# Squaring step of the routed-expert tiles moved from the scalar to the vector engine, with new tile spacing beside the dense experts

A Trainium2 kernel in raw Bass, reviewed for correctness before it was run.

## The reference

~~~python
import numpy as np
import jax
import jax.numpy as jnp
def _softmax(x, axis=-1):
    return jax.nn.softmax(x, axis=axis)
def _gelu(x):
    return jax.nn.gelu(x, approximate=True)
def _silu(x):
    return jax.nn.silu(x)
def _sigmoid(x):
    return jax.nn.sigmoid(x)
def _layernorm(x, axis=-1, eps=1e-05):
    m = jnp.mean(x, axis=axis, keepdims=True)
    v = jnp.var(x, axis=axis, keepdims=True)
    return (x - m) / jnp.sqrt(v + eps)
def _scatter_add(tgt, idx, src, axis=0):
    return tgt.at[idx].add(src)
def _segment_sum(src, seg, n):
    return jax.ops.segment_sum(src, seg, n)
kernel_name = 'mk_hybrid_d1_jaxref_r8_972ff3'
def setup_inputs(seed: int=0):
    np.random.seed(seed)
    _w = jnp.asarray
    def _L0_attn_a_setup():
        import jax, jax.numpy as jnp
        import numpy as np
        INV_SQRT2 = 0.7071067811865476
        def _haar_wavedec(x, level):
            details = []
            a = x
            for _ in range(level):
                e, o = (a[:, :, 0::2, :], a[:, :, 1::2, :])
                details.append((e - o) * INV_SQRT2)
                a = (e + o) * INV_SQRT2
            return [a] + details[::-1]
        def _haar_idwt_step(a, d):
            e = (a + d) * INV_SQRT2
            o = (a - d) * INV_SQRT2
            B, H, Lh, Dh = a.shape
            return jnp.stack([e, o], axis=3).reshape(B, H, 2 * Lh, Dh)
        key = jax.random.key(seed)
        ks = jax.random.split(key, 6)
        B, L, D, H, M = (8, 512, 128, 16, 3)
        Dh = D // H
        return {'query': jax.random.normal(ks[0], (B, L, D), jnp.float32), 'W_qkv': jax.random.normal(ks[1], (3 * D, D), jnp.float32) * 0.02, 'b_qkv': jnp.zeros((3 * D,), jnp.float32), 'W_out': jax.random.normal(ks[2], (D, D), jnp.float32) * 0.02, 'b_out': jnp.zeros((D,), jnp.float32), 'weight_q': jax.random.normal(ks[3], (H, M, Dh), jnp.float32), 'weight_v': jax.random.normal(ks[4], (H, M, Dh), jnp.float32)}
    _L0_attn_a_in = _L0_attn_a_setup()
    def _L0_attn_b_setup():
        import jax, jax.numpy as jnp
        import numpy as np
        D_MODEL = 128
        N_HEADS = 16
        WINDOW = 128
        TOPK_RATIO = 0.25
        N_GLOBAL = 64
        B, N = (2, 256)
        key = jax.random.key(seed)
        ks = jax.random.split(key, 8)
        s = 0.02
        return {'x': jax.random.normal(ks[0], (B, N, D_MODEL), jnp.float32), 'Wq': jax.random.normal(ks[1], (D_MODEL, D_MODEL), jnp.float32) * s, 'bq': jnp.zeros((D_MODEL,), jnp.float32), 'Wk': jax.random.normal(ks[2], (D_MODEL, D_MODEL), jnp.float32) * s, 'bk': jnp.zeros((D_MODEL,), jnp.float32), 'Wv': jax.random.normal(ks[3], (D_MODEL, D_MODEL), jnp.float32) * s, 'bv': jnp.zeros((D_MODEL,), jnp.float32), 'Wo': jax.random.normal(ks[4], (D_MODEL, D_MODEL), jnp.float32) * s, 'bo': jnp.zeros((D_MODEL,), jnp.float32), 'Ws': jax.random.normal(ks[5], (N_HEADS, D_MODEL), jnp.float32) * s, 'bs': jnp.zeros((N_HEADS,), jnp.float32)}
    _L0_attn_b_in = _L0_attn_b_setup()
    def _L0_ffn_setup():
        import jax, jax.numpy as jnp
        import numpy as np
        TOP_K = 2
        key = jax.random.key(seed)
        kx, kg, k1, k2 = jax.random.split(key, 4)
        B, T, D, E, H = (4, 128, 128, 8, 256)
        x = jax.random.normal(kx, (B, T, D), dtype=jnp.float32)
        Wg = jax.random.normal(kg, (D, E), dtype=jnp.float32) * 0.02
        W1 = jax.random.normal(k1, (E, D, H), dtype=jnp.float32) * 0.02
        W2 = jax.random.normal(k2, (E, H, D), dtype=jnp.float32) * 0.02
        return {'x': x, 'Wg': Wg, 'W1': W1, 'W2': W2}
    _L0_ffn_in = _L0_ffn_setup()
    _d = {'L0_attn_a_query': _L0_attn_a_in['query'], 'L0_attn_a_W_qkv': _L0_attn_a_in['W_qkv'], 'L0_attn_a_b_qkv': _L0_attn_a_in['b_qkv'], 'L0_attn_a_W_out': _L0_attn_a_in['W_out'], 'L0_attn_a_b_out': _L0_attn_a_in['b_out'], 'L0_attn_a_weight_q': _L0_attn_a_in['weight_q'], 'L0_attn_a_weight_v': _L0_attn_a_in['weight_v'], 'L0_attn_b_Wq': _L0_attn_b_in['Wq'], 'L0_attn_b_bq': _L0_attn_b_in['bq'], 'L0_attn_b_Wk': _L0_attn_b_in['Wk'], 'L0_attn_b_bk': _L0_attn_b_in['bk'], 'L0_attn_b_Wv': _L0_attn_b_in['Wv'], 'L0_attn_b_bv': _L0_attn_b_in['bv'], 'L0_attn_b_Wo': _L0_attn_b_in['Wo'], 'L0_attn_b_bo': _L0_attn_b_in['bo'], 'L0_attn_b_Ws': _L0_attn_b_in['Ws'], 'L0_attn_b_bs': _L0_attn_b_in['bs'], 'L0_ffn_Wg': _L0_ffn_in['Wg'], 'L0_ffn_W1': _L0_ffn_in['W1'], 'L0_ffn_W2': _L0_ffn_in['W2']}
    _x0 = _d['L0_attn_a_query']
    _d['L0_attn_a_query'] = jax.random.normal(jax.random.fold_in(jax.random.key(seed), 1), (4, 512, 128), dtype=_x0.dtype)
    del _x0
    return _d
def reference(L0_attn_a_query, L0_attn_a_W_qkv, L0_attn_a_b_qkv, L0_attn_a_W_out, L0_attn_a_b_out, L0_attn_a_weight_q, L0_attn_a_weight_v, L0_attn_b_Wq, L0_attn_b_bq, L0_attn_b_Wk, L0_attn_b_bk, L0_attn_b_Wv, L0_attn_b_bv, L0_attn_b_Wo, L0_attn_b_bo, L0_attn_b_Ws, L0_attn_b_bs, L0_ffn_Wg, L0_ffn_W1, L0_ffn_W2):
    def _L0_attn_a_ref(query, W_qkv, b_qkv, W_out, b_out, weight_q, weight_v):
        import jax, jax.numpy as jnp
        import numpy as np
        INV_SQRT2 = 0.7071067811865476
        def _haar_wavedec(x, level):
            details = []
            a = x
            for _ in range(level):
                e, o = (a[:, :, 0::2, :], a[:, :, 1::2, :])
                details.append((e - o) * INV_SQRT2)
                a = (e + o) * INV_SQRT2
            return [a] + details[::-1]
        def _haar_idwt_step(a, d):
            e = (a + d) * INV_SQRT2
            o = (a - d) * INV_SQRT2
            B, H, Lh, Dh = a.shape
            return jnp.stack([e, o], axis=3).reshape(B, H, 2 * Lh, Dh)
        B, L, D = query.shape
        H, M, Dh = weight_q.shape
        qkv = query @ W_qkv.T + b_qkv
        q = qkv[..., :D].reshape(B, L, H, Dh).transpose(0, 2, 1, 3)
        v = qkv[..., 2 * D:].reshape(B, L, H, Dh).transpose(0, 2, 1, 3)
        cq = _haar_wavedec(q, M)
        cv = _haar_wavedec(v, M)
        prod = []
        for j in range(M):
            wq = weight_q[None, :, j, None, :]
            wv = weight_v[None, :, j, None, :]
            prod.append(cq[j] * wq * (cv[j] * wv))
        prod.append(cq[M] * cv[M])
        a = prod[0]
        for d in prod[1:]:
            a = _haar_idwt_step(a, d)
        out = a.transpose(0, 2, 1, 3).reshape(B, L, D)
        return out @ W_out.T + b_out
    def _L0_attn_b_ref(x, Wq, bq, Wk, bk, Wv, bv, Wo, bo, Ws, bs):
        import jax, jax.numpy as jnp
        import numpy as np
        D_MODEL = 128
        N_HEADS = 16
        WINDOW = 128
        TOPK_RATIO = 0.25
        N_GLOBAL = 64
        B, N = (2, 256)
        Bx, Nx, C = x.shape
        H, D = (N_HEADS, C // N_HEADS)
        scale = 1.0 / jnp.sqrt(jnp.asarray(D, x.dtype))
        def heads(t):
            return t.reshape(Bx, Nx, H, D).transpose(0, 2, 1, 3)
        q = heads(x @ Wq.T + bq)
        k = heads(x @ Wk.T + bk)
        v = heads(x @ Wv.T + bv)
        attn = jnp.einsum('bhnd,bhmd->bhnm', q, k) * scale
        idx = jnp.arange(Nx)
        band = jnp.abs(idx[:, None] - idx[None, :]) <= WINDOW
        attn = jnp.where(band[None, None], attn, -jnp.inf)
        local_out = jnp.einsum('bhnm,bhmd->bhnd', jax.nn.softmax(attn, axis=-1), v)
        k_tokens = max(int(Nx * TOPK_RATIO), 1)
        scores = (x @ Ws.T + bs).transpose(0, 2, 1)
        top_idx = jax.lax.top_k(scores, k_tokens)[1]
        gather = lambda t: jnp.take_along_axis(t, top_idx[..., None], axis=2)
        k_t, v_t = (gather(k), gather(v))
        attn_t = jnp.einsum('bhnd,bhkd->bhnk', q, k_t) * scale
        topk_out = jnp.einsum('bhnk,bhkd->bhnd', jax.nn.softmax(attn_t, axis=-1), v_t)
        k_g, v_g = (k[:, :, :N_GLOBAL], v[:, :, :N_GLOBAL])
        attn_g = jnp.einsum('bhnd,bhgd->bhng', q, k_g) * scale
        global_out = jnp.einsum('bhng,bhgd->bhnd', jax.nn.softmax(attn_g, axis=-1), v_g)
        out = (local_out + topk_out + global_out) / 3.0
        out = out.transpose(0, 2, 1, 3).reshape(Bx, Nx, C)
        return out @ Wo.T + bo
    def _L0_ffn_ref(x, Wg, W1, W2):
        import jax, jax.numpy as jnp
        import numpy as np
        TOP_K = 2
        B, T, D = x.shape
        E = W1.shape[0]
        logits = jnp.einsum('btd,de->bte', x, Wg)
        probs = jax.nn.softmax(logits, axis=-1)
        top_w, top_i = jax.lax.top_k(probs, TOP_K)
        top_w = top_w / (jnp.sum(top_w, axis=-1, keepdims=True) + 1e-08)
        N = B * T
        oh = jax.nn.one_hot(top_i.reshape(N, TOP_K), E, dtype=x.dtype)
        combine = jnp.sum(oh * top_w.reshape(N, TOP_K)[..., None], axis=1)
        xt = x.reshape(N, D)
        h = jnp.einsum('td,edh->teh', xt, W1)
        h = jnp.square(jax.nn.relu(h))
        y = jnp.einsum('teh,ehd->ted', h, W2)
        out = jnp.einsum('te,ted->td', combine, y)
        return out.reshape(B, T, D)
    x = L0_attn_a_query
    x = x + _L0_attn_a_ref(_layernorm(x, axis=-1), L0_attn_a_W_qkv, L0_attn_a_b_qkv, L0_attn_a_W_out, L0_attn_a_b_out, L0_attn_a_weight_q, L0_attn_a_weight_v)
    x = x + _L0_ffn_ref(_layernorm(x, axis=-1), L0_ffn_Wg, L0_ffn_W1, L0_ffn_W2)
    x = x + _L0_attn_b_ref(_layernorm(x, axis=-1), L0_attn_b_Wq, L0_attn_b_bq, L0_attn_b_Wk, L0_attn_b_bk, L0_attn_b_Wv, L0_attn_b_bv, L0_attn_b_Wo, L0_attn_b_bo, L0_attn_b_Ws, L0_attn_b_bs)
    x = x + _L0_ffn_ref(_layernorm(x, axis=-1), L0_ffn_Wg, L0_ffn_W1, L0_ffn_W2)
    return x
_drawn_inputs = setup_inputs
def setup_inputs(seed=0):
    import zlib
    import numpy as np
    out = dict(_drawn_inputs(seed))
    spreads = {'L0_attn_a_b_qkv': (0.0, 0.436),
     'L0_attn_a_b_out': (0.0, 0.427),
     'L0_attn_b_bq': (0.0, 2.0),
     'L0_attn_b_bk': (0.0, 2.0),
     'L0_attn_b_bv': (0.0, 1.777),
     'L0_attn_b_bo': (0.0, 0.403),
     'L0_attn_b_bs': (0.0, 0.1)}
    factors = {'L0_attn_a_W_qkv': 3.551,
     'L0_attn_a_weight_q': 4.004,
     'L0_attn_a_weight_v': 3.992,
     'L0_attn_b_Wq': 23.223,
     'L0_attn_b_Wk': 24.367,
     'L0_attn_b_Wv': 8.0,
     'L0_attn_b_Ws': 64.0,
     'L0_ffn_Wg': 8.0,
     'L0_ffn_W1': 8.0,
     'L0_ffn_W2': 8.0}
    for name, (base, spread) in spreads.items():
        noise = np.random.default_rng([zlib.crc32(name.encode()), seed]).standard_normal(out[name].shape)
        drawn = base * np.exp(spread * noise) if base else spread * noise
        out[name] = jnp.asarray(drawn.astype(out[name].dtype))
    for name, factor in factors.items():
        out[name] = (out[name] * factor).astype(out[name].dtype)
    return out
~~~

## The kernel before

This version passed the check below.

Parts that the change does not touch are left out, as marked.

~~~python
from contextlib import ExitStack
import concourse.bass as bass
from concourse import mybir
F32 = mybir.dt.float32
F16 = mybir.dt.float16
BF16 = mybir.dt.bfloat16
ALU = mybir.AluOpType
ACT = mybir.ActivationFunctionType
AX_X = mybir.AxisListType.X
P = 128
B, L, D = 4, 512, 128
T = L // P
H, DH = 16, 8
GROUPS, HG = 4, 4
E, HID = 8, 256
HALVES = HID // P
N_GLOBAL = 64
K_TOP = L // 4
ROUNDS = K_TOP // 8
SLOT = 32
LN_EPS = 1e-5
SCALE = float(1.0 / (DH ** 0.5))
KW = L + N_GLOBAL + K_TOP
KG0, KS0 = L, L + N_GLOBAL
TAKEN = -3.0e38
OFF = -1.0e30
SHIFT = 24
LOCAL, GLOBAL, TOP = range(3)
BANDS = [(0, 16, 0), (16, 32, 1), (32, 64, 2), (64, 128, None)]
UNITS_Q = HG * (T + 2)
UNITS = HG * T + HG + HG // 2
ROWS = T + 2
LEAD = 8
PT_RING = 8
SCORE_RING = 3
PART = DH + 1
NG = B * GROUPS
# ... lines 38 to 51 left out
def scored(u):
    return min(NG * UNITS_Q, UNITS_Q + LEAD + (u + 1) * UNITS_Q // UNITS)
def scored_beside(g, u):
    return range(scored(g * UNITS + u - 1), scored(g * UNITS + u))
def row_unit(u):
    return min(u // HG, T + 1), u - HG * min(u // HG, T + 1)
def row_of(unit):
    g, u = divmod(unit, UNITS)
    return g * ROWS + min(u // HG, T + 1)
QK_AT, NORM_AT, KV_AT, AGAIN_AT = 0, 9, 13, 20
PAIR = 2
ROWS_SEL = PAIR * SLOT
SCORES_AT = (2, 3)
FIRST_ROUNDS = {(2, 4): 1, (2, 5): 1, (2, 6): 2, (3, 0): 2, (3, 1): 2, (3, 2): 2, (3, 3): 2, (3, 4): 1, (3, 5): 2, (3, 6): 1}
FIRST_SCORES = {(3, 4): range(0, 3), (3, 5): range(3, 6), (3, 6): range(6, 9), (3, 7): range(9, 12)}
ZERO_AT = {(0, 3): (1, 0), (0, 4): (1, 1), (0, 7): (1, 2), (1, 0): (1, 3), (1, 3): (2, 0), (1, 4): (2, 1), (1, 7): (2, 2),
           (2, 0): (2, 3), (2, 4): (0, 0), (2, 6): (0, 1), (2, 7): (0, 2), (3, 0): (0, 3)}
MORE_ROUNDS = {(g, u) for g in range(5) for u in range(1, 22, 3)} - {(4, 13), (4, 16), (4, 19)}
WAVE = 3
JT = WAVE * T
NT = (2 * JT * P + E * (P - 1)) // P
REGION = JT * P
SLOTS = E * REGION + P
ROW_W = D + 2
UNUSED = 4096
IN_RING, Y_RING = 8, 4
DENSE = (B - WAVE) * E
TILES_AHEAD = (3, 2, 3, 3)
TILES_BESIDE = (4, 4, 4, 4, 4, 0, 0, 0)
GATE_PARTS = 6
TAILS = {(4, 16): (0, 0), (5, 16): (0, 1), (6, 16): (0, 2), (7, 16): (0, 3),
         (8, 16): (1, 0), (9, 16): (1, 1), (10, 16): (1, 2), (11, 16): (1, 3),
         (12, 16): (2, 0), (12, 18): (2, 1), (13, 7): (2, 2), (13, 16): (2, 3)}
NORMS = {(6, 6): 0, (10, 6): 1, (13, 5): 2}
EXPS = {(7, 18): 0, (11, 18): 1, (13, 18): 2}
GATES = {(7, 19): (0, 0), (7, 21): (0, 1), (8, 1): (0, 2), (8, 3): (0, 3), (8, 5): (0, 4), (8, 6): (0, 5),
         (11, 19): (1, 0), (11, 21): (1, 1), (12, 1): (1, 2), (12, 3): (1, 3), (12, 5): (1, 4), (12, 6): (1, 5),
         (13, 19): (2, 0), (13, 21): (2, 1), (14, 1): (2, 2), (14, 3): (2, 3), (14, 5): (2, 4), (14, 6): (2, 5)}
ROUTES = {(8, 7): 0, (12, 7): 1, (14, 6): 2}
SLOTS_AT = {(8, 8): 0, (12, 8): 1, (14, 7): 2}
TABLE_STEPS = {(14, 11): 0, (14, 14): 1, (14, 17): 2}
SCATTERS = {9: (0, range(0, 4)), 10: (0, range(4, 8)), 13: (1, range(0, 8)), 14: (2, range(0, 8))}
SEL_GROUP, SEL_AT, POS_AT = 5, 7, 11
def shared_bank_uses():
    order = [("qk", 0), ("qk", 1), ("kv", 0), ("again", 0), ("kv", 1)]
    for g in range(NG):
        at = {NORM_AT: ("norm", g - 1)} if g else {}
        if g + 2 < NG:
            at[QK_AT], at[KV_AT] = ("qk", g + 2), ("kv", g + 2)
        if g + 1 < NG:
            at[AGAIN_AT] = ("again", g + 1)
        if g == SEL_GROUP:
            at[SEL_AT], at[POS_AT] = ("sel",), ("pos",)
        for u in range(UNITS):
            if (g, u) in TAILS:
                at[u] = ("tail", *TAILS[g, u])
            if (g, u) in ROUTES:
# ... lines 109 to 118 left out
def tiles_beside(m, half):
    first = sum(TILES_AHEAD) + sum(TILES_BESIDE[:m])
    middle, last = first + (TILES_BESIDE[m] + 1) // 2, first + TILES_BESIDE[m]
    return range(first, middle) if half == 0 else range(middle, last)
def slot_count(slot):
    return len(range(slot, NT, Y_RING))
def build(nc, x, w_qv, w_out, haar, haar_inv, chan, rows, w_gate, w1, w2, w_qkv, w_s, w_o,
          ident, band_q, band_k, tri, iota, tie, kshift, out):
    ctx = ExitStack()
    with ctx:
        def sb(name, shape, dt=F32):
            return ctx.enter_context(nc.sbuf_tensor(name, shape, dt))
        def sem(name):
            return ctx.enter_context(nc.semaphore(name))
        WQV = sb("WQV", [P, 2 * D])
        WOUT = sb("WOUT", [P, D])
        HAAR = sb("HAAR", [P, P])
        HINV = sb("HINV", [P, P])
        CHAN = sb("CHAN", [P, 10])
        ROW = sb("ROW", [P, 5 * D])
        WG = sb("WG", [P, E])
# ... lines 140 to 142 left out
        WQKV = sb("WQKV", [P, 3 * D])
        WS = sb("WS", [P, SLOT])
        WO = sb("WO", [P, D])
        IDENT = sb("IDENT", [P, P])
        BANDQ = sb("BANDQ", [P, 3 * P])
        BANDK = sb("BANDK", [P, 2, P], BF16)
        POS = sb("POS", [P, T, P])
# ... lines 150 to 152 left out
        IDB = sb("IDB", [P, P], BF16)
        IDH = sb("IDH", [P, P], F16)
        TRI = sb("TRI", [P, 2, P], BF16)
        IOTA = sb("IOTA", [P, P], BF16)
        TIE = sb("TIE", [P, E, E])
        KSH = sb("KSH", [P, 3])
        WPROD = sb("WPROD", [P, 3])
        BQV = sb("BQV", [P, 2])
        HALF = sb("HALF", [P, T])
        ZERO = sb("ZERO", [P, 1])
        X = sb("X", [P, B * T, D])
        XNT_ALL = sb("XNT_ALL", [P, B * L])
        COMB = sb("COMB", [P, B * T, E])
        QKV = sb("QKV", [P, B * T, 3 * D])
        VG = sb("VG", [P, B, D])
        STAT = {n: sb(f"STAT_{n}", [P, T, 6]) for n in "agct"}
        MV = {n: sb(f"MV_{n}", [P, T, 2]) for n in "agct"}
        VE = {n: sb(f"VE_{n}", [P, T]) for n in "agct"}
        RSTD = {n: sb(f"RSTD_{n}", [P, T]) for n in "agct"}
        XN = {n: sb(f"XN_{n}", [P, T, D]) for n in "agct"}
        XB = [sb(f"XB{n}", [P, T, D]) for n in range(2)]
        HXT = sb("HXT", [P, L])
        QS = sb("QS", [P, L])
        VS = sb("VS", [P, L])
        PR = sb("PR", [P, L])
        CS = sb("CS", [P, L])
        GM = sb("GM", [P, T])
        GL = sb("GL", [P, T, E])
        GE = sb("GE", [P, T, E])
        GP = sb("GP", [P, T, E])
        GT = sb("GT", [P, T, E, E])
        GQ = sb("GQ", [P, T, E, E])
        GR = sb("GR", [P, T, E])
        SC = sb("SC", [P, L])
        SW = sb("SW", [P, L])
        M8 = sb("M8", [P, 8])
        SEL = sb("SEL", [P, T, P], BF16)
        QST = [sb(f"QST{n}", [P, T, H, SLOT], F16) for n in range(2)]
        KST = [sb(f"KST{n}", [P, T, H, SLOT], F16) for n in range(2)]
        V32 = [sb(f"V32{n}", [P, T, H, SLOT]) for n in range(2)]
        VR = sb("VR", [P, T, H, DH])
        V3 = [sb(f"V3{n}", [P, T, H, 3, DH], BF16) for n in range(2)]
        VGZ = [sb(f"VGZ{n}", [P, H, SLOT]) for n in range(2)]
        OH = [sb(f"OH{n}", [P, HG, T, P], BF16) for n in range(2)]
        QT1 = [sb(f"QT1{n}", [P, L], F16) for n in range(2)]
        QT2 = [sb(f"QT2{n}", [P, L], F16) for n in range(2)]
        KALL = [sb(f"KALL{n}", [P, KW], F16) for n in range(2)]
        KZ_LATER = [[sb(f"KZ{n}{i}", [P, L]) for i in range(HG)] for n in "BC"]
        KZ = [[r[:, :].bitcast(F16) for r in (QS, VS, PR, HXT)],
              *([r[:, :].bitcast(F16) for r in later] for later in KZ_LATER)]
        VSEL = [sb(f"VSEL{n}", [P, HG, SLOT]) for n in range(3)]
        JUNK = [XN[n][:, :, :].rearrange("p t d -> p (t d)") for n in "ac"]
        PT = [sb(f"PT{n}", [P, L]) for n in range(PT_RING)]
        RELU = PT[0:4]
        HID_T = [PT[4:6], PT[6:8]]
        OS = sb("OS", [P, L])
        RD = sb("RD", [P, T * HG, 3])
        NRM = sb("NRM", [P, T * HG, 3, DH])
        AT = sb("AT", [P, T, D])
        ATT = CS
        U32 = mybir.dt.uint32
        MSK = sb("MSK", [P, JT, E], BF16)
        IDX = sb("IDX", [P, 2, JT], U32)
        IDY = sb("IDY", [P, Y_RING], U32)
        PIDX = sb("PIDX", [P, 1])
        EBASE = sb("EBASE", [P, E])
        K128 = sb("K128", [P, JT])
        TILEI = sb("TILEI", [P, NT])
        TABLE = sb("TABLE", [P, NT], mybir.dt.int32)
        small = XN["g"][:, :, :].rearrange("p t d -> p (t d)")
        GW, GK, GS = (small[:, n * T * E:(n + 1) * T * E].rearrange("p (t e) -> p t e", t=T) for n in range(3))
        NTE, FIRST, LAST, COUNT = (small[:, P + n * E:P + (n + 1) * E] for n in range(4))
        TE, TS = (small[:, 2 * P + n * NT:2 * P + (n + 1) * NT] for n in range(2))
        QKV_A, QKV_B = (QKV[:, lo:hi, :].rearrange("p n c -> p (n c)") for lo, hi in ((0, JT), (JT, B * T)))
        XROW = QKV_A[:, 0:2 * JT * ROW_W].rearrange("p (k j c) -> p k j c", k=2, j=JT)
        QKV_A = QKV_A[:, 2 * JT * ROW_W:]
        YST = [QKV_A[:, n * D:(n + 1) * D] for n in range(Y_RING)]
        XTS = [QKV_A[:, (Y_RING + n) * P:(Y_RING + n + 1) * P] for n in range(2)]
        TR = [QKV_A[:, (Y_RING + 2) * P + n * HID:(Y_RING + 2) * P + (n + 1) * HID] for n in range(2)]
        XT_IN = [QKV_B[:, n * ROW_W:(n + 1) * ROW_W] for n in range(IN_RING)]
        OH_FREE = [oh[:].rearrange("p h t q -> p (h t q)").bitcast(F32) for oh in OH]
        TH = [OH_FREE[0][:, n * HID:(n + 1) * HID] for n in range(2)]
        WST = [*KZ_LATER[0], *KZ_LATER[1]]
        YB = [[r.rearrange("p (t d) -> p t d", t=T) for r in pair]
              for pair in ((QS[:, :], VS[:, :]), (PR[:, :], HXT[:, :]), (OH_FREE[1][:, 0:L], OH_FREE[1][:, L:2 * L]))]
        XS = nc.dram_tensor("xs", [SLOTS, ROW_W], F32)
        YT = nc.dram_tensor("yt", [2 * JT * P, D], F32)
        BANK = [ctx.enter_context(nc.psum_tensor(f"BANK{n}", [P, 512], F32)) for n in range(8)]
        UP_BANK, DOWN_BANK = BANK[0:2], BANK[2:4]
        A_BANK, C_BANK = BANK[4:7], BANK[7]
        OUT_BANK = BANK[0]
        P2_BANK = BANK[1:4]
        P1_BANK = BANK[4:7]
        MISC = BANK[7]
        T_BANK, U_BANK, D_BANK = BANK[4], BANK[5:7], BANK[3]
        MISC16 = MISC[:, :].bitcast(F16)
        names = """x0_in x_in first_in rest_in bias_ready consts_ready
# ... lines 250 to 255 left out
            g_twice r_mask r_idx r_table zeroed scattered
            tile_in0 tile_in1 tile_in2 tile_in3 tile_in4 tile_in5 tile_in6 tile_in7 tile_t tile_xt tile_up tile_relu tile_sq tile_down tile_y
            y_out0 y_out1 y_out2 y_out3 y_in0 y_in1 y_in2 x_sum
            t_xb t_mv t_rstd t_xn t_exp t_comb stored dve_step pool_step""".split()
        S = {n: sem(n) for n in names}
        F = [{n: sem(f"ffn{f}_{n}") for n in ("up", "relu", "square", "square_act", "down", "acc")}
             for f in range(2)]
        TILE_IN = [S[f"tile_in{n}"] for n in range(IN_RING)]
        Y_OUT = [S[f"y_out{n}"] for n in range(Y_RING)]
        Y_IN = [S["y_in0"], S["y_in1"], S["y_in2"]]
        KEYS_IN = [S["keys_in0"], S["keys_in1"]]
        TOP_KEYS_IN = [S["top_keys_in0"], S["top_keys_in1"]]
        USES = shared_bank_uses()
# ... lines 269 to 280 left out
        def t_norm(b, t):
            return XROW[:, 0, b * T + t, 0:D] if b < WAVE else XN["t"][:, t, :]
        def c_norm(c):
            return XN["c"] if c < B - 1 else XN["t"]
# ... lines 285 to 292 left out
        def _(sp):
# ... lines 294 to 324 left out
            sp.wait_ge(S["p2_done"], (NG - 2) * UNITS)
            for n in range(NT):
                slot = n % IN_RING
                row = sp.value_load(TABLE[0:1, n:n + 1], min_val=0, max_val=E * JT)
# ... lines 329 to 339 left out
            for slot in range(Y_RING):
                sp.wait_ge(Y_OUT[slot], 16 * slot_count(slot))
            for b in range(WAVE):
                for k in range(2):
                    first = k * JT * P + b * L
                    sp.dma_start(YB[b][k], YT[first:first + L, :].rearrange("(t p) d -> p t d", p=P)).then_inc(Y_IN[b], 16)
            for b in range(WAVE):
                sp.wait_ge(S["x_sum"], b + 1)
                store(b)
            sp.wait_ge(F[1]["acc"], DENSE)
            store(B - 1)
            sp.wait_ge(S["stored"], 16 * B)
        @block.gpsimd
        def _(pool):
# ... lines 354 to 470 left out
            for g in range(NG):
                b = g // GROUPS
                for a in range(WAVE):
                    if (g, a) in ((6, 0), (10, 1), (13, 2)):
                        rstd("t", a)
# ... lines 476 to 492 left out
            attended(NG - 1)
            for n in range(NT):
                tile_out(n)
                if n == tiles_ahead(1)[-1]:
                    rstd("t", B - 1)
        @block.scalar
        def _(act):
# ... lines 500 to 531 left out
            def tail(b, k):
# ... lines 533 to 535 left out
                elif k == 2:
                    act.wait_ge(S["misc_full"], full("tail", b, 2))
                    nc.scalar.copy(XNT_ALL[:, cols(b)], MISC[:, :]).then_inc(S["misc_free"], 1)
                    if b < WAVE:
                        j = slice(b * T, (b + 1) * T)
                        nc.scalar.copy(XROW[:, 1, j, 0:D], XROW[:, 0, j, 0:D]).then_inc(S["g_twice"], 1)
# ... lines 542 to 544 left out
            def ffn(f, beside):
                s = F[f]
                def hidden(n):
# ... lines 548 to 555 left out
                    act.wait_ge(s["relu"], u)
                    nc.scalar.activation(HID_T[n % 2][0][:, :], RELU[(u - 1) % 4][:, :], ACT.Square).then_inc(s["square"], 1)
                    act.wait_ge(s["relu"], u + 1)
                    nc.scalar.activation(HID_T[n % 2][1][:, :], RELU[u % 4][:, :], ACT.Square).then_inc(s["square_act"], 1)
                hidden(0)
                for n in range(B * E):
# ... lines 562 to 647 left out
                for u in range(UNITS):
                    probability(g, u)
                    if g + 2 < NG:
                        if u == QK_AT + 1:
                            queries_qk(g + 2)
                        elif u == QK_AT + 4:
                            local_keys_qk(g + 2)
                        elif u == QK_AT + 6:
                            global_keys_qk(g + 2)
                    if (g, u) in EXPS:
                        t_exp(EXPS[g, u])
                    if u == 3 and g:
                        outputs(g - 1)
                    if u == 8 and 2 <= b < B:
                        if g % GROUPS == 0:
                            stack_first_parts(b)
                        elif g % GROUPS == 1:
                            value_first_parts(b)
                    if (g, u - 1) in TAILS:
                        tail(*TAILS[g, u - 1])
                    if u == AGAIN_AT and g + 1 < NG:
                        transposed_again(g + 1)
            outputs(NG - 1)
            def tile_copy(n):
                act.wait_ge(S["tile_t"], n + 1)
                nc.scalar.copy(XTS[n % 2], T_BANK[:, 0:P]).then_inc(S["tile_xt"], 1)
            def tile_hidden(n):
                act.wait_ge(S["tile_up"], n + 1)
                nc.scalar.activation(TR[n % 2], U_BANK[n % 2][:, 0:HID], ACT.Relu).then_inc(S["tile_relu"], 1)
                if n >= 2:
                    act.wait_ge(S["tile_down"], n - 1)
                act.wait_ge(S["tile_relu"], n + 1)
                nc.scalar.activation(TH[n % 2], TR[n % 2], ACT.Square).then_inc(S["tile_sq"], 1)
            def tile_step(i):
                if i + 1 < NT:
                    tile_copy(i + 1)
                tile_hidden(i)
            s = F[1]
            def hidden(n):
                for hh in range(HALVES):
                    u = n * HALVES + hh
                    act.wait_ge(s["up"], u + 1)
                    if n >= 2:
                        act.wait_ge(s["square_act" if hh else "square"], n - 1)
                    nc.scalar.activation(RELU[u % 4][:, :], UP_BANK[hh][:, :], ACT.Relu).then_inc(s["relu"], 1)
                if n >= 2:
                    act.wait_ge(s["down"], n - 1)
                act.wait_ge(s["relu"], u)
                nc.scalar.activation(HID_T[n % 2][0][:, :], RELU[(u - 1) % 4][:, :], ACT.Square).then_inc(s["square"], 1)
                act.wait_ge(s["relu"], u + 1)
                nc.scalar.activation(HID_T[n % 2][1][:, :], RELU[u % 4][:, :], ACT.Square).then_inc(s["square_act"], 1)
            tile_copy(0)
            for k in range(4):
                for i in tiles_ahead(k):
                    tile_step(i)
                if k in (0, 2):
                    tail(B - 1, k)
            hidden(0)
            t_exp(B - 1)
            for m in range(DENSE):
                for i in tiles_beside(m, 0):
                    tile_step(i)
                if m + 1 < DENSE:
                    hidden(m + 1)
                for i in tiles_beside(m, 1):
                    tile_step(i)
        @block.vector
        def _(dve):
# ... lines 716 to 724 left out
            def normalize(n, b, to=None):
                dve.wait_ge(S[n + "_rstd"], b + 1)
                to = to or XN[n]
                for t in range(T):
                    dst = t_norm(b, t) if n == "t" else to[:, t, :]
                    last = nc.vector.tensor_scalar(dst, X[:, b * T + t, :], MV[n][:, t, 0:1],
                                                   RSTD[n][:, t:t + 1], ALU.subtract, ALU.mult)
                last.then_inc(S[n + "_xn"], 1)
            def gate_differences(logits, done):
# ... lines 734 to 736 left out
            def weights(dst):
                return nc.vector.tensor_tensor(dst, GL[:, :, :], GM[:, :].unsqueeze(2).to_broadcast([P, T, E]), ALU.mult)
            def gate_part(n, b, part):
                routes = n == "t" and b < WAVE
                j = slice(b * T, (b + 1) * T)
                if part == 0:
                    dve.wait_ge(S[n + "_exp"], b + 1)
                    link(nc.vector.reduce_sum(GM[:, :], GE[:, :, :], AX_X))
                    link(nc.vector.reciprocal(GM[:, :], GM[:, :]))
                    link(nc.vector.tensor_tensor(GP[:, :, :], GE[:, :, :], GM[:, :].unsqueeze(2).to_broadcast([P, T, E]), ALU.mult))
                elif part == 1:
                    mine = GP[:, :, :].unsqueeze(3).to_broadcast([P, T, E, E])
# ... lines 749 to 751 left out
                elif part == 2:
                    link(nc.vector.tensor_tensor(GQ[:, :, :, :], GQ[:, :, :, :], TIE[:, :, :].unsqueeze(1).to_broadcast([P, T, E, E]), ALU.mult))
                    link(nc.vector.tensor_tensor(GT[:, :, :, :], GT[:, :, :, :], GQ[:, :, :, :], ALU.add))
                elif part == 3:
# ... lines 756 to 758 left out
                    link(nc.vector.scalar_tensor_tensor(out=GL[:, :, :], in0=GR[:, :, :], scalar=2.0, in1=GP[:, :, :],
                                                        op0=ALU.is_lt, op1=ALU.mult))
                elif part == 4:
                    link(nc.vector.reduce_sum(GM[:, :], GL[:, :, :], AX_X))
# ... lines 763 to 768 left out
                elif part == 5 and routes:
                    for k in range(2):
                        link(nc.vector.scalar_tensor_tensor(out=GK, in0=GR[:, :, :], scalar=float(k), in1=GW,
                                                            op0=ALU.is_equal, op1=ALU.mult))
                        link(nc.vector.reduce_sum(XROW[:, k, j, D], GK, AX_X))
            def gate(n, b):
                for part in range(GATE_PARTS):
                    gate_part(n, b, part)
            def slots(b):
                j = slice(b * T, (b + 1) * T)
                dve.wait_ge(S["misc_full"], full("route", b))
                if b == WAVE - 1:
                    link(nc.vector.tensor_copy(COUNT, MISC[:, T * E:T * E + E]))
                nc.vector.tensor_tensor(GS, MISC[:, 0:T * E].rearrange("p (t e) -> p t e", t=T),
                                        EBASE[:, :].unsqueeze(1).to_broadcast([P, T, E]), ALU.add).then_inc(S["misc_free"], 1)
                dve.wait_ge(S["misc_free"], free("route", b) + 1)
                for k in range(2):
                    link(nc.vector.scalar_tensor_tensor(out=GK, in0=GR[:, :, :], scalar=float(k), in1=GS,
                                                        op0=ALU.is_equal, op1=ALU.mult))
                    with nc.allow_low_precision(reason="row numbers, whole and below 2 ** 24"):
                        last = nc.vector.reduce_sum(IDX[:, k, j], GK, AX_X)
# ... lines 790 to 792 left out
            def table(part):
                flat = GT[:, :, :, :].rearrange("p t e f -> p (t e f)")
                many = flat[:, 0:E * JT].rearrange("p (e k) -> p e k", e=E)
                earlier = flat[:, E * JT:E * JT + E * E].rearrange("p (e f) -> p e f", e=E)
                begun = GQ[:, :, :, :].rearrange("p t e f -> p (t e f)")[:, 0:NT * E].rearrange("p (n e) -> p n e", e=E)
                if part == 0:
                    link(nc.vector.tensor_tensor(many, COUNT.unsqueeze(2).to_broadcast([P, E, JT]),
                                                 K128[:, :].unsqueeze(1).to_broadcast([P, E, JT]), ALU.is_gt))
                    link(nc.vector.reduce_sum(NTE, many, AX_X))
                    link(nc.vector.tensor_tensor(earlier, TIE[:, :, :], NTE.unsqueeze(1).to_broadcast([P, E, E]), ALU.mult))
                    link(nc.vector.reduce_sum(FIRST, earlier, AX_X))
                    link(nc.vector.tensor_tensor(LAST, FIRST, NTE, ALU.add))
                elif part == 1:
                    link(nc.vector.tensor_tensor(begun, TILEI[:, :].unsqueeze(2).to_broadcast([P, NT, E]),
                                                 LAST.unsqueeze(1).to_broadcast([P, NT, E]), ALU.is_ge))
                    link(nc.vector.reduce_sum(TE, begun, AX_X))
                    link(nc.vector.tensor_tensor(begun, begun, NTE.unsqueeze(1).to_broadcast([P, NT, E]), ALU.mult))
                    link(nc.vector.reduce_sum(TS, begun, AX_X))
                else:
                    link(nc.vector.tensor_tensor(TS, TILEI[:, :], TS, ALU.subtract))
                    link(nc.vector.scalar_tensor_tensor(out=TS, in0=TE, scalar=float(JT), in1=TS, op0=ALU.mult, op1=ALU.add))
                    nc.vector.tensor_scalar(TABLE[:, :], TS, float(E * JT), None, ALU.min).then_inc(S["r_table"], 1)
            def routing_constants():
                dve.wait_ge(S["rest_in"], 160)
                scratch = GT[:, :, :, :].rearrange("p t e f -> p (t e f)")[:, 0:P]
                nc.vector.tensor_scalar(EBASE[:, :], IOTA32[:, 0:E], float(REGION), -float(REGION + 1), ALU.mult, ALU.add)
                nc.vector.tensor_scalar(K128[:, :], IOTA32[:, 0:JT], float(P), -float(P), ALU.mult, ALU.add)
                nc.vector.tensor_scalar(TILEI[:, :], IOTA32[:, 0:NT], -1.0, None, ALU.add)
                link(nc.vector.tensor_tensor(scratch, IDENT[:, :], IOTA32[:, :], ALU.mult))
                link(nc.vector.reduce_sum(PIDX[:, :], scratch, AX_X))
                link(nc.vector.tensor_scalar(PIDX[:, :], PIDX[:, :], -float(P + 1 + UNUSED), None, ALU.add))
            def row_numbers():
                dve.wait_ge(S["stack"], WAVE)
                dve.wait_ge(S["stack_v"], WAVE)
                link(nc.vector.tensor_scalar(XROW[:, :, :, D + 1], IOTA[:, 0:2 * JT].rearrange("p (k j) -> p k j", k=2),
                                             float(P), PIDX[:, 0:1], ALU.mult, ALU.add))
            def tile_y(n):
                slot, row = n % Y_RING, XT_IN[n % IN_RING]
                dve.wait_ge(S["tile_down"], n + 1)
                if n >= Y_RING:
                    dve.wait_ge(Y_OUT[slot], 16 * (n // Y_RING))
                nc.vector.tensor_scalar(IDY[:, slot:slot + 1], row[:, D + 1:D + 2], float(UNUSED), None, ALU.add)
                nc.vector.tensor_scalar(YST[slot], D_BANK[:, 0:D], row[:, D:D + 1], None, ALU.mult).then_inc(S["tile_y"], 1)
            def add_experts(b):
                dve.wait_ge(Y_IN[b], 32)
                x = X[:, seq(b), :]
                link(nc.vector.tensor_tensor(x, x, YB[b][0], ALU.add))
                nc.vector.tensor_tensor(x, x, YB[b][1], ALU.add).then_inc(S["x_sum"], 1)
            def a_step(s, a):
                if s == 1:
                    dve.wait_ge(S["a_qv_s"], 2 * a + 2)
                    q, v, pr = (z[:, :].rearrange("p (t c) -> p t c", t=T) for z in (QS, VS, PR))
                    for lo, hi, w in BANDS:
                        if w is None:
                            last = nc.vector.tensor_tensor(pr[:, :, lo:hi], q[:, :, lo:hi], v[:, :, lo:hi], ALU.mult)
                        else:
                            nc.vector.scalar_tensor_tensor(out=pr[:, :, lo:hi], in0=q[:, :, lo:hi], scalar=WPROD[:, w:w + 1],
                                                           in1=v[:, :, lo:hi], op0=ALU.mult, op1=ALU.mult)
                    last.then_inc(S["a_prod"], 1)
                elif s == 3:
                    dve.wait_ge(S["a_back"], a + 1)
                    dve.wait_ge(S["a_xb"], a + 1)
                    nc.vector.tensor_tensor(X[:, seq(a), :], A_BANK[1][:, :].rearrange("p (t d) -> p t d", t=T),
                                            XB[a % 2][:, :, :], ALU.add).then_inc(S["a_x1"], 1)
                    dve.wait_ge(S["a_x1"], a + 1)
                    stats("g", a)
# ... lines 859 to 895 left out
            def ffn(f, before, after):
                s = F[f]
                for n in range(B * E):
# ... lines 899 to 903 left out
                    for t in range(T):
                        xt = X[:, b * T + t, :]
                        last = nc.vector.scalar_tensor_tensor(out=xt, in0=DOWN_BANK[n % 2][:, t * P:(t + 1) * P],
                                                              scalar=COMB[:, b * T + t, e:e + 1], in1=xt,
                                                              op0=ALU.mult, op1=ALU.add)
                    last.then_inc(s["acc"], 1)
                    after(b, e)
# ... lines 911 to 927 left out
            def places(w, bank):
                return nc.vector.tensor_tensor(POS[:, :, sel_columns(w)], bank[:, 0:T * ROWS_SEL].rearrange("p (t s) -> p t s", t=T),
                                               SEL[:, :, 0:ROWS_SEL], ALU.mult)
            def gathered_kv(g):
                dve.wait_ge(S["misc_full"], full("kv", g))
# ... lines 933 to 959 left out
            def divide(g):
# ... lines 961 to 966 left out
                nc.vector.tensor_tensor(NRM[:, :, :, :], v[:, :, :, 0:DH],
                                        RD[:, :, :].unsqueeze(3).to_broadcast([P, T * HG, 3, DH]),
                                        ALU.mult).then_inc(S["misc_free"], 1)
            def maxima(units):
                for v in units:
# ... lines 972 to 975 left out
            dve.wait_ge(S["first_in"], 16 * 9)
            nc.vector.tensor_tensor(WPROD[:, :], CHAN[:, 0:3], CHAN[:, 3:6], ALU.mult)
            nc.vector.tensor_scalar(BQV[:, :], CHAN[:, 6:8], float(8 ** 0.5), None, ALU.mult).then_inc(S["bias_ready"], 1)
            dve.wait_ge(S["bias_ready"], 1)
            normalize("a", 0)
# ... lines 981 to 1035 left out
                        if taken[1] == 2 * ROUNDS:
                            mask(1)
                    if (g, u) == (SEL_GROUP + 1, 1):
                        row_numbers()
                    if (g, u) in SLOTS_AT:
                        slots(SLOTS_AT[g, u])
                    if (g, u) in TABLE_STEPS:
                        table(TABLE_STEPS[g, u])
                    if (g, u) == (SEL_GROUP, SEL_AT + 1):
                        dve.wait_ge(S["misc_full"], full("sel"))
                        marks(MISC).then_inc(S["misc_free"], 1)
                    if (g, u) == (SEL_GROUP, POS_AT + 1):
                        dve.wait_ge(S["misc_full"], full("pos"))
                        places(1, MISC).then_inc(S["misc_free"], 1)
                    if (g, u) in GATES:
                        gate_part("t", *GATES[g, u])
                    if (g, u) in NORMS:
                        tail(NORMS[g, u], 2)
                    if u == NORM_AT + 1 and g:
                        divide(g - 1)
                    if u == KV_AT + 1 and g + 2 < NG:
                        gathered_kv(g + 2)
                    if (g, u - 1) in TAILS:
                        a, k = TAILS[g, u - 1]
                        if k != 2:
                            tail(a, k)
            divide(NG - 1)
            s = F[1]
            for k in range(4):
                for i in tiles_ahead(k):
                    if k == 2 and i == tiles_ahead(k)[-1]:
                        tail(B - 1, 2)
                    tile_y(i)
                if k in (1, 3):
                    tail(B - 1, k)
            for m in range(DENSE):
                for i in tiles_beside(m, 0):
                    tile_y(i)
                    if m == 0:
                        gate_part("t", B - 1, 2 * (i - tiles_beside(m, 0)[0]))
                        gate_part("t", B - 1, 2 * (i - tiles_beside(m, 0)[0]) + 1)
                if m == 0:
                    gate_part("t", B - 1, 4)
                    dve.wait_ge(S["t_comb"], 1)
                dve.wait_ge(s["down"], m + 1)
                if m:
                    dve.wait_ge(s["acc"], m)
                for t in range(T):
                    xt = X[:, (B - 1) * T + t, :]
                    last = nc.vector.scalar_tensor_tensor(out=xt, in0=DOWN_BANK[0][:, t * P:(t + 1) * P],
                                                          scalar=COMB[:, (B - 1) * T + t, m:m + 1], in1=xt,
                                                          op0=ALU.mult, op1=ALU.add)
                last.then_inc(s["acc"], 1)
                for i in tiles_beside(m, 1):
                    tile_y(i)
            for b in range(WAVE):
                add_experts(b)
        @block.tensor
        def _(pe):
            mm = nc.tensor.matmul
            def transposes(dst, src):
                for t in range(T):
                    last = nc.tensor.transpose(dst[:, t * P:(t + 1) * P], src[:, t, :], IDENT[:, :])
                return last
            def gating(dst, b):
                for t in range(T):
                    last = mm(dst[:, t * E:(t + 1) * E], XNT_ALL[:, cols(b, t)], WG[:, :], start=True, stop=True)
                return last
            def a_step(s, a):
                if s == 0:
                    pe.wait_ge(S["a_xn"], a + 1)
                    pe.wait_ge(S["g_sub"], a)
                    for t in range(T):
                        last = mm(A_BANK[0][:, t * P:(t + 1) * P], XN["a"][:, t, :], HAAR[:, :], start=True, stop=True)
                    last.then_inc(S["a_haar"], 1)
                elif s == 1:
                    pe.wait_ge(S["a_haar_s"], a + 1)
                    for n in range(2):
                        mm(A_BANK[1 + n][:, :], WQV[:, n * D:(n + 1) * D], HXT[:, :], start=True, stop=True).then_inc(S["a_qv"], 1)
                elif s == 2:
                    pe.wait_ge(S["a_prod"], a + 1)
                    for t in range(T):
                        last = mm(A_BANK[0][:, t * P:(t + 1) * P], PR[:, t * P:(t + 1) * P], WOUT[:, :], start=True, stop=True)
                    last.then_inc(S["a_coef"], 1)
# ... lines 1120 to 1168 left out
            def route(b):
# ... lines 1170 to 1172 left out
                for t in range(T):
                    for j in range(j0 + t, -1, -1):
                        last = mm(MISC[:, t * E:(t + 1) * E], TRI[:, 0 if j == j0 + t else 1, :], MSK[:, j, :],
                                  start=(j == j0 + t), stop=(j == 0))
                if b == WAVE - 1:
                    for j in range(JT):
                        last = mm(MISC[:, T * E:T * E + E], TRI[:, 1, :], MSK[:, j, :], start=(j == 0), stop=(j == JT - 1))
# ... lines 1180 to 1185 left out
            def tile_up(n):
                pe.wait_ge(S["tile_xt"], n + 1)
                if n >= 2:
                    pe.wait_ge(S["tile_relu"], n - 1)
                for hh in range(HALVES):
                    last = mm(U_BANK[n % 2][:, hh * P:(hh + 1) * P], WST[n % IN_RING][:, hh * P:(hh + 1) * P], XTS[n % 2],
                              start=True, stop=True)
                last.then_inc(S["tile_up"], 1)
            def tile_down(n):
                pe.wait_ge(S["tile_sq"], n + 1)
                if n:
                    pe.wait_ge(S["tile_y"], n)
                for hh in range(HALVES):
                    last = mm(D_BANK[:, 0:D], TH[n % 2][:, hh * P:(hh + 1) * P],
                              WST[n % IN_RING][:, HID + hh * D:HID + (hh + 1) * D], start=(hh == 0), stop=(hh == HALVES - 1))
                last.then_inc(S["tile_down"], 1)
            def tile_step(i):
                if i + 1 < NT:
                    tile_up(i + 1)
                if i + 2 < NT:
                    tile_turn(i + 2)
                tile_down(i)
            def transpose_stack(dst, src, g):
                c = g % GROUPS * HG
# ... lines 1210 to 1466 left out
            tail(B - 1, 3)
            for m in range(DENSE):
                if m + 1 < DENSE:
                    up(m + 1)
                for i in tiles_beside(m, 0):
# ... lines 1472 to 1483 left out
def kernel(**inputs):
# ... lines 1485 to 1488 left out
    A, M, W = "L0_attn_a_", "L0_attn_b_", "L0_ffn_"
# ... lines 1490 to 1534 left out
    args = {n: nc.dram_tensor(n, v.shape, mybir.dt.from_np(v.dtype), kind="ExternalInput").ap()
            for n, v in arrays.items()}
    out = nc.dram_tensor("out", (B * L, D), F32, kind="ExternalOutput").ap()
# ... lines 1538 to 1542 left out
~~~

## The change

The closing phase runs 31 gathered expert tiles beside the dense experts of the last batch, and the scalar engine carried both the ReLU and the square of every tile. The change gives the square to the vector engine as a `tensor_tensor` multiply, issued one tile ahead of the output scaling so that the tensor engine does not wait for it. The tiles beside the dense experts are packed into the first four steps, five to each. The first batch's expert sum is then added before the last dense step, so that its store can start earlier.

~~~diff
--- before.py
+++ after.py
@@ -76,9 +76,9 @@
 UNUSED = 4096
 IN_RING, Y_RING = 8, 4
 DENSE = (B - WAVE) * E
 TILES_AHEAD = (3, 2, 3, 3)
-TILES_BESIDE = (4, 4, 4, 4, 4, 0, 0, 0)
+TILES_BESIDE = (5, 5, 5, 5, 0, 0, 0, 0)
 GATE_PARTS = 6
 TAILS = {(4, 16): (0, 0), (5, 16): (0, 1), (6, 16): (0, 2), (7, 16): (0, 3),
          (8, 16): (1, 0), (9, 16): (1, 1), (10, 16): (1, 2), (11, 16): (1, 3),
          (12, 16): (2, 0), (12, 18): (2, 1), (13, 7): (2, 2), (13, 16): (2, 3)}
@@ -672,13 +672,11 @@
                 act.wait_ge(S["tile_t"], n + 1)
                 nc.scalar.copy(XTS[n % 2], T_BANK[:, 0:P]).then_inc(S["tile_xt"], 1)
             def tile_hidden(n):
                 act.wait_ge(S["tile_up"], n + 1)
+                if n >= 2:
+                    act.wait_ge(S["tile_sq"], n - 1)
                 nc.scalar.activation(TR[n % 2], U_BANK[n % 2][:, 0:HID], ACT.Relu).then_inc(S["tile_relu"], 1)
-                if n >= 2:
-                    act.wait_ge(S["tile_down"], n - 1)
-                act.wait_ge(S["tile_relu"], n + 1)
-                nc.scalar.activation(TH[n % 2], TR[n % 2], ACT.Square).then_inc(S["tile_sq"], 1)
             def tile_step(i):
                 if i + 1 < NT:
                     tile_copy(i + 1)
                 tile_hidden(i)
@@ -825,9 +823,16 @@
                 dve.wait_ge(S["stack"], WAVE)
                 dve.wait_ge(S["stack_v"], WAVE)
                 link(nc.vector.tensor_scalar(XROW[:, :, :, D + 1], IOTA[:, 0:2 * JT].rearrange("p (k j) -> p k j", k=2),
                                              float(P), PIDX[:, 0:1], ALU.mult, ALU.add))
+            def tile_square(n):
+                dve.wait_ge(S["tile_relu"], n + 1)
+                if n >= 2:
+                    dve.wait_ge(S["tile_down"], n - 1)
+                nc.vector.tensor_tensor(TH[n % 2], TR[n % 2], TR[n % 2], ALU.mult).then_inc(S["tile_sq"], 1)
             def tile_y(n):
+                if n + 1 < NT:
+                    tile_square(n + 1)
                 slot, row = n % Y_RING, XT_IN[n % IN_RING]
                 dve.wait_ge(S["tile_down"], n + 1)
                 if n >= Y_RING:
                     dve.wait_ge(Y_OUT[slot], 16 * (n // Y_RING))
@@ -1060,8 +1065,9 @@
                         if k != 2:
                             tail(a, k)
             divide(NG - 1)
             s = F[1]
+            tile_square(0)
             for k in range(4):
                 for i in tiles_ahead(k):
                     if k == 2 and i == tiles_ahead(k)[-1]:
                         tail(B - 1, 2)
@@ -1087,9 +1093,11 @@
                                                           op0=ALU.mult, op1=ALU.add)
                 last.then_inc(s["acc"], 1)
                 for i in tiles_beside(m, 1):
                     tile_y(i)
-            for b in range(WAVE):
+                if m == DENSE - 2:
+                    add_experts(0)
+            for b in range(1, WAVE):
                 add_experts(b)
         @block.tensor
         def _(pe):
             mm = nc.tensor.matmul
~~~

## The check

The check is the build for the chip, then a run in the instruction-level simulator with its race detector on. The run must end, and the outputs must be finite and agree with the reference within bounds. The ways it can end:

A. it passes
B. a data race: two accesses to the same memory (SBUF, PSUM or DRAM) that nothing orders, a PSUM bank conflict among them
C. a semaphore race: a wait that different increments can meet, or an increment or clear that is not ordered with a wait and can change what the wait sees
D. deadlock or hang: instructions wait on each other for ever, whether the build finds the cycle, the simulator stops, or the run times out
E. NaN or inf turns up in an output or on the way
F. wrong values: finite, but they differ from the reference by more than the check allows
G. a read of memory that was never written or still holds another tile's data, or an access out of bounds
H. the build refuses the kernel: no space, an operand or instruction that the hardware rules do not allow, or a check of the builder such as low-precision accumulation
I. the chip stops the program with an error

## The review, before the run

**Tile counts.** `NT` is (3072 + 1016) // 128 = 31. `TILES_AHEAD` sums to 11, and `TILES_BESIDE` sums to 20 before and after. All 31 tiles are still issued.

**Buffers of the moved square.**
- `TR[n % 2]`: the ReLU of n waits for `tile_sq >= n - 1`, so square n-2 has read it. Safe.
- `TH[n % 2]`: square n waits for `tile_down >= n - 1`, so down n-2 has read it. Safe.
- Square n reads `TR` after `tile_relu >= n + 1`. Down n still waits for `tile_sq >= n + 1`. Safe.
- `XTS`: copy i+1 follows `tile_hidden(i - 1)`, which waits for `tile_up >= i`. Safe.
- `U_BANK` and `D_BANK` keep their waits on `tile_relu` and `tile_y`.
- `TH` lies over `OH[0]`. The first square follows ReLU 0, which follows `tile_up`, so the earlier ordering carries over.
- Operands are fp32 in SBUF on the same partitions. The multiply equals the Square activation.

**Early `add_experts(0)`.** It runs at m = 6, after the last tile at m = 3. sync engine's loads wait for `Y_OUT`. The `x_sum` order is still 0, 1, 2. Safe.

**Order of waits across engines.** `tile_y(n)` now begins with `tile_square(n + 1)`. The vector engine therefore cannot finish tile n until the scalar engine has done ReLU n+1. At each group boundary, whatever the scalar engine does between steps n and n+1 must not need vector work placed after `tile_y(n)`.

- After tile 2, the scalar engine runs `tail(B - 1, 0)`. It needs the tensor engine's tail, which is behind down 2 and not behind `tile_y(2)`. Clear.
- After tile 4, the scalar engine goes straight to step 5. Clear.
- After tile 7, the scalar engine runs `tail(B - 1, 2)`. It needs the normalised rows from vector `tail(B - 1, 2)`, which is placed before `tile_y(7)`. Clear.
- After tile 10, the scalar engine runs `hidden(0)` and `t_exp(B - 1)` before step 11. The vector engine runs `tile_y(10)` and only then `tail(B - 1, k)` with k = 3.

The last boundary closes a cycle. `tile_y(10)` starts with `tile_square(11)`, which waits for `tile_relu >= 12`. The scalar engine has issued only ReLUs 0 to 10, so the semaphore stands at 11. ReLU 11 is queued behind `t_exp(B - 1)`.

The exponential needs the logit differences that vector `tail(B - 1, 3)` makes through `gate_differences`, and that tail sits behind `tile_square(11)`. The body of `t_exp` is left out, but the schedule agrees: `TAILS` has (7, 16): (0, 3), the vector side runs it at unit 17, and `EXPS` has (7, 18): 0.

The tensor engine can finish down 10 and the gating matmuls. It then stops, because `tile_up(12)` needs copy 12 from scalar step 11. Nothing breaks the cycle. In the old version `tile_y(10)` needed down 10 and its `Y_OUT` slot but no later ReLU, so the tail was reached.

**A second fault behind it.** `tiles_beside(0, 0)` now holds (5 + 1) // 2 = 3 tiles, not 2. The loop calls gate parts 0 to 5, and the trailing `gate_part("t", B - 1, 4)` then runs part 4 again. Part 5 does nothing for this batch.

Part 4 probably ends by writing `COMB` and raising `t_comb`. If so, `dve.wait_ge(S["t_comb"], 1)` is met by the first write, and the second is unordered with the `COMB[...]` scalar reads. The Trainium skill's VectorE page says a same-engine read after write needs a semaphore. This would be a data race, but it lies after tile 10 and is never reached.

**Least trusted place:** `tile_square(n + 1)` at the head of `tile_y`, at n = 10.

Chances: A 3%, B 6%, C 2%, D 86%, E 0.5%, F 1%, G 0.5%, H 0.5%, I 0.5%.

Forecast: D

## The result

The version deadlocked.

~~~text
DeadlockException: Deadlock detected!
simulate(): machine quiescent with 7 timeline(s) still parked — deadlock:
  core 0 I-10911: parked on SemWait { wait: SyncWait { sync_type: semaphore, id: 180, ant_name: Some("tile_xt"), wait_mode: sem_ge_imm, wait_value: Some(13), wait_reg: None }, receive_overhead_ns: 12 }
  core 0 I-11302: parked on SemWait { wait: SyncWait { sync_type: semaphore, id: 185, ant_name: Some("tile_y"), wait_mode: sem_ge_imm, wait_value: Some(11), wait_reg: None }, receive_overhead_ns: 0 }
  core 0 I-1629: parked on SemWait { wait: SyncWait { sync_type: semaphore, id: 185, ant_name: Some("tile_y"), wait_mode: sem_ge_imm, wait_value: Some(11), wait_reg: None }, receive_overhead_ns: 8 }
  core 0 I-3462: parked on SemWait { wait: SyncWait { sync_type: semaphore, id: 159, ant_name: Some("misc_free"), wait_mode: sem_ge_imm, wait_value: Some(85), wait_reg: None }, receive_overhead_ns: 8 }
  core 0 I-3464: parked on DeviceAcquire { device: Engine { engine: Activation, component: WAIT_STAGE }, role: OTHER, parts: DeviceParts { mask: 65535, mode: 0 } }
  core 0 I-3466: parked on DeviceAcquire { device: Engine { engine: Activation, component: WAIT_STAGE }, role: OTHER, parts: DeviceParts { mask: 65535, mode: 0 } }
  core 0 I-5846: parked on SemWait { wait: SyncWait { sync_type: semaphore, id: 182, ant_name: Some("tile_relu"), wait_mode: sem_ge_imm, wait_value: Some(12), wait_reg: None }, receive_overhead_ns: 11 }
  Core 0: DVE waits for ACT, ACT waits for DVE.
  Core 0: DVE is stuck at I-5846 (EventSemaphore, just before kernel.py:831): tile_relu (Sem182) is 11 and must be >= 12. ACT I-3467 (Activation, kernel.py:678) would add 1, but comes 3 instructions after I-3462, where ACT is stuck; 19 more instructions would add to it.
  Core 0: ACT is stuck at I-3462 (Activation, kernel.py:544): misc_free (Sem159) is 84 and must be >= 85. DVE I-5855 (TensorTensor, kernel.py:733) would add 1, but comes 6 instructions after I-5846, where DVE is stuck.
  Core 0: SP is stuck at I-11302 (FusedRegOps, just before kernel.py:333): tile_y (Sem185) is 10 and must be >= 11. DVE I-5851 (TensorScalarPtr, kernel.py:840) would add 1, but comes 4 instructions after I-5846, where DVE is stuck; 20 more instructions would add to it.
  Core 0: PE is stuck at I-10911 (EventSemaphore, just before kernel.py:1199): tile_xt (Sem180) is 12 and must be >= 13. ACT I-3464 (TensorCopy, kernel.py:673) would add 1, but comes 1 instruction after I-3462, where ACT is stuck; 18 more instructions would add to it.
[cut]
~~~

## The repair

A later version passed the same check. Against the failing version:

~~~diff
--- before.py
+++ after.py
@@ -1063,27 +1063,27 @@
                     if (g, u - 1) in TAILS:
                         a, k = TAILS[g, u - 1]
                         if k != 2:
                             tail(a, k)
             divide(NG - 1)
             s = F[1]
             tile_square(0)
             for k in range(4):
                 for i in tiles_ahead(k):
-                    if k == 2 and i == tiles_ahead(k)[-1]:
-                        tail(B - 1, 2)
+                    if k >= 2 and i == tiles_ahead(k)[-1]:
+                        tail(B - 1, k)
                     tile_y(i)
-                if k in (1, 3):
+                if k == 1:
                     tail(B - 1, k)
             for m in range(DENSE):
                 for i in tiles_beside(m, 0):
                     tile_y(i)
-                    if m == 0:
+                    if m == 0 and i < tiles_beside(m, 0)[0] + 2:
                         gate_part("t", B - 1, 2 * (i - tiles_beside(m, 0)[0]))
                         gate_part("t", B - 1, 2 * (i - tiles_beside(m, 0)[0]) + 1)
                 if m == 0:
                     gate_part("t", B - 1, 4)
                     dve.wait_ge(S["t_comb"], 1)
                 dve.wait_ge(s["down"], m + 1)
                 if m:
                     dve.wait_ge(s["acc"], m)
                 for t in range(T):
~~~

## Which parts matter

Each of these was run through the same check:

- only the part of the repair at lines 1072 to 1075 (from `if k == 2 and i == tiles_ahead(k)[-1]:`) of the failing version: failed with a data race ("RaceCondition: Single-core race (core 0) / WRITE(GM) without proper synchronization with prior op READ(GM) which is DVE instruction #1369, but this WRITE is only synchronized with DVE instructions through #1368. / Prior Instruction I-5901 : DVE TensorTensor wait:S[dve_step]>=232 out=[dt.float32@COMB_set+96:[[128, 128], [1, 32]]] in=[dt.float32@GL_set:[[32, 128], [1, 32]], dt.float32@GM_set:[[4, 128], [1, 4], [0, 8]]] op=AluOpType.mult  update:S[t_comb]++1")
- only the part of the repair at lines 1080 to 1080 (from `if m == 0:`) of the failing version: deadlocked, as before

## Why

The fault is the place of `tile_square(n + 1)` at the head of `tile_y(n)`, taken together with where the last batch's tail stands on the vector engine.

`TILES_AHEAD` is (3, 2, 3, 3), so the groups ahead are tiles 0–2, 3–4, 5–7 and 8–10. Tile 11 is the first of `tiles_beside(0, 0)`.

**Code order on the vector engine:** `tile_y(10)`, whose first act is `tile_square(11)` with `dve.wait_ge(S["tile_relu"], n + 1)`, that is at least 12. Only after `tile_y(10)` comes `if k in (1, 3): tail(B - 1, k)` with k = 3.

**Code order on the scalar engine:** `tile_step(10)`, `hidden(0)`, `t_exp(B - 1)`, then `tile_step(11)`, which issues copy 12 and ReLU 11.

The scalar engine is stuck at kernel.py:544, waiting for `misc_free` to reach 85 from 84. The missing increment is a TensorTensor at kernel.py:733, six instructions after the vector engine's wait. By the line numbers these lie in `t_exp` and `gate_differences`, whose bodies are left out.

The vector engine is stuck because `tile_relu` is 11: ReLUs 0 to 10 have run. ReLU 11 comes three instructions after the scalar engine's wait. Each engine waits for something queued behind the other's wait.

The other parked engines follow. The tensor engine's wait for `tile_xt` ≥ 13 fits `tile_up(12)`, which needs copy 12 from scalar step 11. The sync engine waits for `tile_y` ≥ 11, which `tile_y(10)` would give.

Before the change, `tile_y(10)` waited on tensor work and an output slot but on no later ReLU, so the vector engine reached the tail.

**The repair.** The lines from `if k >= 2 and i == tiles_ahead(k)[-1]:` to `if k == 1:` put `tail(B - 1, 3)` ahead of `tile_y(10)`. The tail needs the tensor engine's gating, which follows `tile_down(10)`. That needs square 10 and `tile_y(9)`, both already issued on the vector engine. The increment of `misc_free` no longer stands behind the wait for ReLU 11. This cures the cycle. With this part alone the run no longer deadlocked but failed with a data race, and the other part alone deadlocked as before.

**The second fault.** `TILES_BESIDE[0]` = 5 makes `tiles_beside(0, 0)` hold (5 + 1) // 2 = 3 tiles, where 4 gave 2. The loop then calls gate parts 0 to 5, and the trailing call runs part 4 again.

The reported prior instruction reads `GM` and `GL`, writes `COMB` at offset 96 (batch 3) and updates `t_comb`. This is the `weights` product, so it belongs to the first run of part 4. It waits on `dve_step` but its printed update is only `t_comb`. The rerun opens with `link(nc.vector.reduce_sum(GM[:, :], GL[:, :, :], AX_X))`, and nothing orders that write after the product's read of `GM`.

The guard `i < tiles_beside(m, 0)[0] + 2` restores parts 0 to 3 in the loop and one part 4. It removes the repeated write and has nothing to do with the deadlock.

The early `add_experts(0)` is untouched by the repair and stands in the passing version. With the old `TILES_BESIDE`, tile 11 would still be the first tile after `t_exp(B - 1)`, so the deadlock should stay (not run).

The evidence does not settle whether the repeated part 4 would also race on `COMB`.

## On a chip

Yes: the two engines wait for increments that stand behind each other's waits, so the kernel would never finish. This rests on the order of the code and on the Trainium skill's page "Debugging Trainium Hangs", which names an unsatisfiable set of semaphore waits as a cause of kernel hangs; no chip run is shown.

## The review in hindsight

The review named the cause and the letter. The deciding step was to walk each group boundary and ask what the scalar engine does between two tile steps. At the fourth it counted: "The scalar engine has issued only ReLUs 0 to 10, so the semaphore stands at 11. ReLU 11 is queued behind `t_exp(B - 1)`." The tool prints the same numbers, and the predicted stop of the tensor engine at `tile_up(12)` fits its wait for `tile_xt` at 13.

It also found the repeated part 4 and rightly placed it behind the deadlock. What it missed is the scratch buffer. It wrote, hedged because the end of part 4 is left out, that the second write "is unordered with the `COMB[...]` scalar reads", but the run with only the tail moved stops earlier, on a write of `GM` against the earlier read of `GM`. Two printed lines pointed to that: part 4 opens with a `reduce_sum` into `GM`, and `weights` reads `GM`; the call of `weights` in part 4 is in the lines left out. Whether the write of `COMB` would race as well is not settled.

## What to carry to other kernels

When a step moves to another engine and is issued one trip ahead, the engine's trip n now depends on the producer's trip n+1. At every group boundary, list what the producer does between those two trips, and check that none of it needs, directly or through another engine, work the consumer has queued behind that early wait. When a loop's tile count changes, count again any work tied to the loop index: a third trip here made one part run twice, which raced on its scratch buffer once the deadlock was out of the way.
